# A change to a kernel

A Trainium2 kernel in Tile for eight cores. Each change is traced through the code before it is run; then its result is given, and at the end why.

## The inputs

From the reference program:

~~~python
kernel_name = 'mk_adj_resnorm_d4_adj_r2_d05767'
~~~

The reference program's inputs, by name, type and shape, before any split over the cores:

~~~text
x: bfloat16 [4096, 128]
adj: bfloat16 [4096, 4096]
L0_gnn_kernel: bfloat16 [128, 128]
L0_gnn_bias: bfloat16 [128]
L0_gnn_beta: bfloat16 [4096]
L1_gnn_W: bfloat16 [128, 256]
L1_gnn_b: bfloat16 [128]
L2_gnn_W: bfloat16 [128, 128]
L2_gnn_b: bfloat16 [128]
L2_gnn_gamma: bfloat16 [128]
L2_gnn_beta: bfloat16 [128]
L3_gnn_W_self: bfloat16 [128, 128]
L3_gnn_W_neigh: bfloat16 [128, 128]
~~~

## The kernel

This version passes the check below.

~~~python
from contextlib import ExitStack
import concourse.bass as bass
import concourse.tile as tile
from concourse import mybir
from concourse.masks import make_identity
BF = mybir.dt.bfloat16
F32 = mybir.dt.float32
ACT = mybir.ActivationFunctionType
ALU = mybir.AluOpType
AX = mybir.AxisListType
ENG = mybir.EngineType
R8 = ("core_a", "core_b", "hbm")
NQ = 4
NR = 8
EPS = 1e-5
SLOPE = 0.2
def input_shard_spec():
    return {"adj": (R8, None), "L0_gnn_beta": (R8,)}
def kernel(tc, ins, outs):
    nc = tc.nc
    with ExitStack() as st:
        st.enter_context(tc.manual_schedule(engines={ENG.PE, ENG.DVE, ENG.Activation}))
        body(nc, tc, ins, outs[0], st)
def body(nc, tc, ins, out, st):
    adj, x, beta0 = ins["adj"], ins["x"], ins["L0_gnn_beta"]
    cst = st.enter_context(tc.sbuf_pool(name="cst", bufs=1))
    big = st.enter_context(tc.sbuf_pool(name="big", bufs=1))
    wk = st.enter_context(tc.sbuf_pool(name="wk", bufs=3))
    pt = st.enter_context(tc.psum_pool(name="pt", bufs=2))
    pagg = st.enter_context(tc.psum_pool(name="pagg", bufs=1))
    py = st.enter_context(tc.psum_pool(name="py", bufs=2))
    xg = [[big.tile([128, NR, 128], BF, name=f"xg{l}_{q}") for q in range(NQ)] for l in range(1, 4)]
    xo = big.tile([128, NR, NQ, 128], BF, name="xo")
    stats_all = big.tile([128, NR, 9], F32, name="stats_all")
    adjT = [big.tile([128, NQ, 8, 128], BF, name=f"adjT{m}") for m in range(4)]
    def aT_chunk(q, k, r):
        return adjT[r // 2][:, q, (r % 2) * 4 + k, :]
    def aT_rows(k, r, p0, n):
        return adjT[r // 2][:, :, (r % 2) * 4 + k, p0:p0 + n].rearrange("j q p -> j p q")
    pieces = [(q, 0) for q in range(4)] + [(q, m) for m in (1, 2, 3) for q in range(3)] + [(3, m) for m in (1, 2, 3)]
    warm = cst.tile([128, 128], BF, name="warm")
    nc.vector.memset(warm[:], 0.0)
    eps_t = cst.tile([128, 1], F32, name="eps_t")
    nc.vector.memset(eps_t[:], EPS)
    row0 = cst.tile([128, 128], BF, name="row0")
    b1 = cst.tile([128, 128], BF, name="b1")
    for t in (row0, b1):
        nc.vector.memset(t[:], 0.0)
    nc.vector.memset(row0[0:1, :], 1.0)
    sq0 = cst.tile([128, 1], F32, name="sq0")
    nc.scalar.activation(out=sq0[:], in_=eps_t[:], func=ACT.Sqrt)
    ident = cst.tile([128, 128], BF, name="ident")
    make_identity(nc, ident[:])
    x_own = cst.tile([128, NQ, 128], BF, name="x_own")
    x_all = [big.tile([128, 2, NQ, 128], BF, name=f"x_all{m}") for m in range(4)]
    beta_c = cst.tile([128, NQ], BF, name="beta_c")
    bias_bc = cst.tile([128, 128], BF, name="bias_bc")
    gb = cst.tile([128, 3], BF, name="gb")
    adj_sb, wts = {}, {}
    adjv = adj.rearrange("(p q) j -> p q j", q=NQ)
    xv = x.rearrange("(r p q) f -> p r q f", p=128, q=NQ)
    def load(dst, src):
        nc.sync.dma_start(out=dst, in_=src)
    def load_adj(qs, ms):
        t = big.tile([128, len(qs), len(ms) * 1024], BF, name=f"adj{qs[0]}_{ms[0]}")
        src = adjv[:, qs[0]:qs[-1] + 1, ms[0] * 1024:(ms[-1] + 1) * 1024]
        parts = 2 if not adj_sb else 1
        for i in range(parts):
            cols = bass.ts(i, len(ms) * 1024 // parts)
            load(t[:, :, cols], src[:, :, cols])
        for i, q in enumerate(qs):
            for j, m in enumerate(ms):
                adj_sb[q, m] = t[:, i, bass.ts(j, 1024)]
    def load_x(m):
        load(x_all[m][:], xv[:, 2 * m:2 * m + 2])
    def load_w(nm):
        wts[nm] = cst.tile(list(ins[nm].shape), BF, name="w_" + nm)
        load(wts[nm][:], ins[nm][:, :])
    pid = nc.sync.partition_id()
    loaded = []
    for q, m in pieces:
        load_adj((q,), (m,))
        if m not in loaded and (q, m) != (0, 0):
            load_x(m)
            loaded.append(m)
        if (q, m) == (1, 1):
            load_w("L0_gnn_kernel")
        if (q, m) == (2, 2):
            load(x_own[:], x[bass.ds(pid * 512, 512), :].rearrange("(p q) f -> p q f", q=NQ))
            load(bias_bc[:], ins["L0_gnn_bias"][None, :].to_broadcast([128, 128]))
            load(beta_c[:], beta0.rearrange("(p q) -> p q", q=NQ))
    load_w("L1_gnn_W")
    load(b1[0:1, :], ins["L1_gnn_b"][None, :])
    load_w("L2_gnn_W")
    load_w("L3_gnn_W_self")
    load_w("L3_gnn_W_neigh")
    with nc.allow_non_contiguous_dma(reason="three 128-element vectors"):
        load(gb[:, 0:1], ins["L2_gnn_gamma"][:, None])
        load(gb[:, 1:2], ins["L2_gnn_beta"][:, None])
        load(gb[:, 2:3], ins["L2_gnn_b"][:, None])
    cc = st.enter_context(tc.collective(
        replica_groups=[list(range(8))],
        shared_outs=[t[:] for l in xg for t in l] + [xo[:]] + [stats_all[:]], sems=18))
    sems = cc.sems
    dcopy = lambda o, i: nc.vector.tensor_copy(out=o, in_=i)
    acopy = lambda o, i: nc.scalar.copy(out=o, in_=i)
    def transp(dst, src, eng, in_py=False):
        p = py.tile([128, 1024], BF, name="y") if in_py else pt.tile([128, 1024], BF, name="ptr")
        nc.tensor.transpose(p[:, :128], src, ident[:])
        eng(dst, p[:, :128])
    def keep_warm(n):
        p = pagg.tile([128, 128], F32, name="agg2")
        for i in range(n):
            nc.tensor.matmul(p[:], lhsT=warm[:], rhs=warm[:], start=True, stop=True)
    xa = [big.tile([128, 8, 130], BF, name=f"xa{m}") for m in range(4)]
    xa_own = cst.tile([128, NQ, 130], BF, name="xa_own")
    for t in xa + [xa_own]:
        nc.vector.memset(t[:, :, 128:129], 1.0)
    aN = [cst.tile([128, 128], BF, name=f"aN{q}")[:] for q in range(NQ)]
    sc = cst.tile([128, 2, NQ], F32, name="sc")
    scb = cst.tile([128, NQ, 2], F32, name="scb")
    deg = cst.tile([128, NQ], F32, name="deg")
    inv0 = cst.tile([128, NQ], F32, name="inv0")
    xb0 = [cst.tile([128, 128], F32, name=f"xb0_{q}")[:] for q in range(NQ)]
    dbeta = [cst.tile([128, 128], BF, name=f"dbeta{q}")[:] for q in range(NQ)]
    aT = [cst.tile([128, 128], BF, name=f"aT{q}")[:] for q in range(NQ)]
    xn = [[cst.tile([128, 128], BF, name=f"xn{l}_{q}")[:] for q in range(NQ)] for l in range(1, 4)]
    xn.append([cst.tile([128, 128], BF, name=f"xn4_{q}")[:] for q in range(NQ)])
    xT2 = cst.tile([128, 128, NQ], BF, name="xT2")
    xT = {1: [cst.tile([128, 128], BF, name=f"xT1_{q}")[:] for q in range(NQ)], 2: [xT2[:, :, q] for q in range(NQ)]}
    cen = cst.tile([128, 128], BF, name="cen")
    nm0 = cst.tile([128, NQ], F32, name="nm0")
    W0c = cst.tile([128, 128], BF, name="W0c")
    W0t = cst.tile([128, 128], BF, name="W0t")
    W1T = cst.tile([128, 2, 128], BF, name="W1T")
    W3c = [cst.tile([128, 128], BF, name=f"W3c{i}") for i in range(2)]
    def T(q, k, before=None):
        p = pt.tile([128, 1024], BF, name="ptr")
        av = adj_sb[q, k].rearrange("i (r p k) -> i r k p", p=128, k=4)
        for rr in range(2):
            for kk in range(4):
                nc.tensor.transpose(p[:, bass.ts(rr * 4 + kk, 128)], av[:, rr, kk], ident[:])
        if before:
            before()
        nc.vector.tensor_copy(out=adjT[k][:, q].rearrange("j c i -> j (c i)"), in_=p[:])
    ps = {}
    def augment(m):
        dcopy(xa[m][:, :, 0:128], x_all[m][:].rearrange("p r q f -> p (r q) f"))
    def A0(q, k):
        if k == 0:
            ps[0, q] = pagg.tile([128, 129], F32, name=f"agg{q}")
        for c in range(8):
            nc.tensor.matmul(ps[0, q][:], lhsT=aT_chunk(q, c % 4, 2 * k + c // 4), rhs=xa[k][:, c, 0:129], start=k == 0 and c == 0, stop=False)
        if k == 3:
            nc.tensor.matmul(ps[0, q][:], lhsT=dbeta[q], rhs=xa_own[:, q, 0:129], start=False, stop=True)
    def evac(l, q):
        acopy(aT[q], ps[l, q][:])
    def send(l, q):
        dst, s = xg[l - 1][q], sems[(l - 1) * 4 + q]
        cc.remote_dma_broadcast_einops(dst[:], xw2[q] if l == 2 else xn[l - 1][q], remote_sem=s, repeat="R p f -> S p R f")
        cc.wait_inc(s, 16, acquire=[dst[:]])
    t_, mv_, sd_ = {}, {}, {}
    bs_ = {}
    def ln_bs(l, q):
        bs_[l, q] = cst.tile([128, 6], F32, name=f"ln_s{l}_{q}")
        nc.vector.bn_stats(out=bs_[l, q][:], in_=t_[l, q][:])
    def ln_ba(l, q):
        mv_[l, q] = cst.tile([128, 2], F32, name=f"ln_mv{l}_{q}")
        nc.vector.bn_aggr(out=mv_[l, q][:], in_=bs_[l, q][:])
    def ln_stats(l, q):
        ln_bs(l, q)
        ln_ba(l, q)
    def ln_sd(l, q):
        sd_[l, q] = cst.tile([128, 1], F32, name=f"ln_sd{l}_{q}")
        if l == 1:
            nc.scalar.activation(out=sd_[l, q][:], in_=mv_[l, q][:, 1:2], func=ACT.Sqrt, bias=eps_t[:], scale=1.0)
        else:
            sq = wk.tile([128, 128], BF, name="ln_sq")
            ss = wk.tile([128, 1], F32, name="ln_ss")
            nc.scalar.activation(out=sq[:], in_=t_[l, q][:], func=ACT.Square, accum_out=ss[:])
            nc.scalar.activation(out=sd_[l, q][:], in_=ss[:], func=ACT.Sqrt, bias=eps_t[:], scale=1.0 / 128)
    def ln_out(l, q, eng=nc.vector):
        rs = sc[:, 0, q:q + 1] if l == 2 else cst.tile([128, 1], F32, name=f"ln_rs{l}_{q}")[:]
        nc.vector.reciprocal(out=rs, in_=sd_[l, q][:])
        if l == 1:
            eng.tensor_scalar(out=xn[l][q], in0=t_[l, q][:], scalar1=mv_[l, q][:, 0:1], scalar2=rs, op0=ALU.subtract, op1=ALU.mult)
        elif eng is nc.scalar:
            eng.mul(out=xn[l][q], in_=t_[l, q][:], mul=rs)
        else:
            eng.tensor_scalar(out=xn[l][q], in0=t_[l, q][:], scalar1=rs, scalar2=None, op0=ALU.mult)
    y_ = {}
    def new_y(l, q):
        y_[l, q] = py.tile([128, 128], F32, name="y")
        return y_[l, q]
    def new_t(l, q):
        t_[l, q] = cst.tile([128, 128], F32, name=f"t{l}_{q}")
        return t_[l, q]
    def deg_of(q):
        nc.vector.reciprocal(out=inv0[:, q:q + 1], in_=ps[0, q][:, 128:129])
    def y0(q):
        nc.tensor.matmul(new_y(0, q)[:], lhsT=aT[q], rhs=W0c[:], start=True, stop=True)
    def t0(q):
        deg_of(q)
        nc.vector.scalar_tensor_tensor(out=new_t(0, q)[:], in0=y_[0, q][:], scalar=inv0[:, q:q + 1], in1=xb0[q], op0=ALU.mult, op1=ALU.add)
    def ownT(l, q, eng=acopy):
        transp(xT[l][q], xn[l - 1][q], eng)
    def A(l, q, ks, rs=range(NR)):
        for k in ks:
            if (l, q) not in ps:
                ps[l, q] = pagg.tile([128, 128], F32, name=f"agg{q}")
                seen[l, q] = 0
            for r in rs:
                nc.tensor.matmul(ps[l, q][:], lhsT=xg[l - 1][k][:, r, :], rhs=aT_chunk(q, k, r),
                                 start=seen[l, q] == 0, stop=seen[l, q] == 31)
                seen[l, q] += 1
    seen = {}
    def own0(q):
        junk = wk.tile([128, 128], F32, name="junk")
        nc.scalar.activation(out=junk[:], in_=xb0[q], func=ACT.Copy, scale=-1.0 / 128, accum_out=nm0[:, q:q + 1])
    perm = cst.tile([128, NQ, 128], BF, name="perm")
    mask = cst.tile([128, 2, NQ], F32, name="mask")
    def make_perm():
        nc.gpsimd.tensor_copy(out=perm[:].rearrange("p b (a q) -> p (b a) q", q=NQ), in_=ident[:].unsqueeze(2).to_broadcast([128, 128, NQ]))
        for i in range(2):
            nc.vector.reduce_sum(out=mask[:, i], in_=ident[:].rearrange("p (g q) -> p q g", q=NQ), axis=AX.X)
    keep_warm(20)
    make_perm()
    first = [pieces.index((0, m)) for m in range(4)]
    def aN_of(q):
        acopy(aN[q], ps[0, q][:, 0:128])
    def aT_of(q):
        transp(aT[q], aN[q], acopy, in_py=True)
    for s in range(12):
        T(*pieces[s], (lambda: augment(first.index(s))) if s in first[1:] else None)
        if s == 0:
            augment(0)
        if s == 1:
            keep_warm(2)
        if s:
            A0(*pieces[s - 1])
        if s == 5:
            nc.vector.tensor_scalar(out=cen[:], in0=ident[:], scalar1=-1.0 / 128, scalar2=None, op0=ALU.add)
        if s == 8:
            transp(W0t[:], wts["L0_gnn_kernel"][:], acopy, in_py=True)
        if s == 9:
            p = py.tile([128, 128], F32, name="y")
            nc.tensor.matmul(p[:], lhsT=W0t[:], rhs=cen[:], start=True, stop=True)
            acopy(W0c[:], p[:])
        if s == 10:
            nc.gpsimd.tensor_copy(out=xa_own[:, :, 0:128], in_=x_own[:])
            for q in range(NQ):
                nc.gpsimd.tensor_add(out=xb0[q], in0=x_own[:, q], in1=bias_bc[:])
                own0(q)
            for q in range(NQ):
                nc.gpsimd.tensor_scalar(out=xb0[q], in0=xb0[q], scalar1=nm0[:, q:q + 1], scalar2=None, op0=ALU.add)
        if s >= 10:
            for q in (2 * s - 20, 2 * s - 19):
                nc.vector.tensor_scalar(out=dbeta[q], in0=ident[:], scalar1=beta_c[:, q:q + 1], scalar2=None, op0=ALU.mult)
    aN_of(0)
    T(2, 3)
    aT_of(0)
    A0(1, 3)
    y0(0)
    aN_of(1)
    def tail0(q):
        t0(q)
        ln_sd(0, q)
    T(3, 1, lambda: t0(0))
    aT_of(1)
    ln_sd(0, 0)
    A0(2, 3)
    y0(1)
    aN_of(2)
    def before32():
        t0(1)
        aT_of(2)
        ln_out(0, 0, nc.scalar)
        send(1, 0)
    T(3, 2, before32)
    ln_sd(0, 1)
    A0(3, 1)
    y0(2)
    def before33():
        t0(2)
        ln_out(0, 1, nc.scalar)
        send(1, 1)
    T(3, 3, before33)
    ln_sd(0, 2)
    A0(3, 2)
    A(1, 0, (0,))
    A0(3, 3)
    ln_out(0, 2, nc.scalar)
    send(1, 2)
    aN_of(3)
    A(1, 1, (0,))
    aT_of(3)
    A(1, 0, (1,), range(7))
    y0(3)
    A(1, 0, (1,), range(7, 8))
    t0(3)
    ln_sd(0, 3)
    ln_out(0, 3)
    send(1, 3)
    A(1, 1, (1,))
    A(1, 2, (0,))
    ownT(1, 0)
    W2c = cst.tile([128, 128], BF, name="W2c")
    p = py.tile([128, 128], F32, name="y")
    nc.tensor.matmul(p[:], lhsT=cen[:], rhs=wts["L2_gnn_W"][:], start=True, stop=True)
    acopy(W2c[:], p[:])
    A(1, 3, (0,))
    ownT(1, 1)
    A(1, 0, (2,))
    ownT(1, 2)
    for h in range(2):
        transp(W1T[:, h], wts["L1_gnn_W"][:, bass.ts(h, 128)], acopy, in_py=True)
    A(1, 1, (2,))
    ownT(1, 3)
    def y1(q):
        y = new_y(1, q)
        nc.tensor.matmul(y[:], lhsT=row0[:], rhs=b1[:], start=True, stop=False)
        nc.tensor.matmul(y[:], lhsT=xT[1][q], rhs=W1T[:, 0], start=False, stop=False)
        nc.tensor.matmul(y[:], lhsT=aT[q], rhs=W1T[:, 1], start=False, stop=True)
    xw2 = [cst.tile([128, 128], BF, name=f"xw2_{q}")[:] for q in range(NQ)]
    t1T = [cst.tile([128, 128], BF, name=f"t1T{q}")[:] for q in range(NQ)]
    def t1_T(q):
        transp(t1T[q], t_[1, q][:], acopy)
    def w2(q):
        nc.tensor.matmul(new_y(2, q)[:], lhsT=t1T[q], rhs=W2c[:], start=True, stop=True)
    def out1(q):
        rs = cst.tile([128, 1], F32, name=f"ln_rs1_{q}")
        nc.vector.reciprocal(out=rs[:], in_=sd_[1, q][:])
        nc.vector.tensor_scalar(out=xw2[q], in0=y_[2, q][:], scalar1=rs[:], scalar2=None, op0=ALU.mult)
        send(2, q)
        rs1[q] = rs
    rs1 = {}
    def xn2_of(q):
        nc.vector.tensor_scalar(out=xn[1][q], in0=t_[1, q][:], scalar1=mv_[1, q][:, 0:1], scalar2=rs1[q][:], op0=ALU.subtract, op1=ALU.mult)
    def t1(q):
        t_[1, q] = cst.tile([128, 128], BF, name=f"t1_{q}")
        nc.vector.scalar_tensor_tensor(out=t_[1, q][:], in0=y_[1, q][:], scalar=0.0, in1=xn[0][q], op0=ALU.max, op1=ALU.add)
    A(1, 0, (3,))
    evac(1, 0)
    A(1, 1, (3,))
    evac(1, 1)
    y1(0)
    t1(0)
    ln_stats(1, 0)
    A(1, 2, (1,))
    t1_T(0)
    ln_sd(1, 0)
    y1(1)
    t1(1)
    A(1, 2, (2,), range(6))
    w2(0)
    out1(0)
    A(1, 2, (2,), range(6, 8))
    t1_T(1)
    ln_stats(1, 1)
    xn2_of(0)
    A(1, 2, (3,))
    evac(1, 2)
    w2(1)
    ln_sd(1, 1)
    out1(1)
    A(1, 3, (1,))
    y1(2)
    t1(2)
    ln_stats(1, 2)
    xn2_of(1)
    A(1, 3, (2,))
    A(1, 3, (3,), range(5))
    t1_T(2)
    A(1, 3, (3,), range(5, 8))
    evac(1, 3)
    ln_sd(1, 2)
    A(2, 0, (0,), range(3))
    w2(2)
    out1(2)
    A(2, 0, (0,), range(3, 8))
    y1(3)
    t1(3)
    ln_stats(1, 3)
    xn2_of(2)
    A(2, 0, (1,))
    A(2, 1, (0,), range(4))
    t1_T(3)
    ln_sd(1, 3)
    A(2, 1, (0,), range(4, 8))
    A(2, 1, (1,), range(2))
    w2(3)
    out1(3)
    xn2_of(3)
    degc = cst.tile([128, NQ], F32, name="degc")
    nc.vector.reciprocal(out=deg[:], in_=inv0[:])
    nc.vector.tensor_sub(out=deg[:], in0=deg[:], in1=beta_c[:])
    nc.vector.tensor_scalar(out=degc[:], in0=deg[:], scalar1=1.0, scalar2=None, op0=ALU.max)
    nc.vector.reciprocal(out=sc[:, 1], in_=degc[:])
    ownT(2, 0)
    A(2, 1, (1,), range(2, 8))
    ownT(2, 1)
    A(2, 0, (2,))
    A(2, 1, (2,))
    ownT(2, 2)
    A(2, 2, (0, 1))
    ownT(2, 3)
    hs = wk.tile([128, 9], F32, name="hs")
    hs3 = wk.tile([128, 18], F32, name="hs3")
    hmv3 = wk.tile([128, 2], F32, name="hmv3")
    nc.vector.memset(hs[:, 0:1], 384.0)
    h_sb = cst.tile([128, 512], F32, name="h_sb")
    gam = cst.tile([128, 3], F32, name="gam")
    dcopy(gam[:, 0:1], gb[:, 0:1])
    nc.vector.tensor_scalar(out=gam[:, 1:2], in0=gb[:, 0:1], scalar1=-1.0, scalar2=None, op0=ALU.mult)
    nc.vector.tensor_mul(out=gam[:, 2:3], in0=gb[:, 0:1], in1=gb[:, 2:3])
    def h_of(q):
        nc.vector.bn_stats(out=hs[:, 3:9] if q == 3 else hs3[:, 6 * q:6 * q + 6], in_=ps[2, q][:])
        nc.scalar.activation(out=h_sb[:, bass.ts(q, 128)], in_=ps[2, q][:], func=ACT.Identity, scale=gam[:, 0:1], bias=gam[:, 2:3])
    A(2, 0, (3,))
    h_of(0)
    A(2, 1, (3,))
    h_of(1)
    A(2, 2, (2, 3))
    h_of(2)
    nc.vector.bn_aggr(out=hmv3[:], in_=hs3[:])
    dcopy(hs[:, 1:2], hmv3[:, 0:1])
    nc.vector.tensor_scalar(out=hs[:, 2:3], in0=hmv3[:, 1:2], scalar1=384.0, scalar2=None, op0=ALU.mult)
    A(2, 3, (0,))
    Wz = cst.tile([128, 128], BF, name="Wz")
    W3t = [cst.tile([128, 128], BF, name=f"W3t{i}") for i in range(2)]
    for i, nm in enumerate(("L3_gnn_W_self", "L3_gnn_W_neigh")):
        transp(W3t[i][:], wts[nm][:], acopy)
    A(2, 3, (1, 2, 3))
    h_of(3)
    cc.remote_dma_broadcast_einops(stats_all[:], hs[:], remote_sem=sems[16], repeat="R p f -> S p R f")
    cc.wait_inc(sems[16], 16, acquire=[stats_all[:]])
    keep_warm(12)
    for i in range(2):
        p = py.tile([128, 128], F32, name="y")
        nc.tensor.matmul(p[:], lhsT=W3t[i][:], rhs=cen[:], start=True, stop=True)
        acopy(W3c[i][:], p[:])
    pz = pagg.tile([128, 128], F32, name="agg1")
    nc.tensor.matmul(pz[:], lhsT=cen[:], rhs=W3c[0][:], start=True, stop=True)
    keep_warm(20)
    hmv = wk.tile([128, 2], F32, name="hmv")
    nc.vector.bn_aggr(out=hmv[:], in_=stats_all[:].rearrange("p r s -> p (r s)"))
    hmg = wk.tile([128, 1], F32, name="hmg")
    nc.vector.scalar_tensor_tensor(out=hmg[:], in0=hmv[:, 0:1], scalar=gb[:, 2:3], in1=gam[:, 1:2], op0=ALU.add, op1=ALU.mult)
    hsd = wk.tile([128, 1], F32, name="hsd")
    nc.scalar.activation(out=hsd[:], in_=hmv[:, 1:2], func=ACT.Sqrt, bias=eps_t[:], scale=1.0)
    acopy(Wz[:], pz[:])
    hrs = wk.tile([128, 1], F32, name="hrs")
    nc.vector.reciprocal(out=hrs[:], in_=hsd[:])
    hsh = wk.tile([128, 1], F32, name="hsh")
    nc.vector.scalar_tensor_tensor(out=hsh[:], in0=hmg[:], scalar=hrs[:], in1=gb[:, 1:2], op0=ALU.mult, op1=ALU.add)
    u = [cst.tile([128, 128], BF, name=f"u{q}") for q in range(NQ)]
    v = cst.tile([128, 128, NQ], BF, name="v")
    def bn_u(q):
        hq = h_sb[:, bass.ts(q, 128)]
        if q < 2:
            nc.vector.tensor_scalar(out=u[q][:], in0=hq, scalar1=hrs[:], scalar2=hsh[:], op0=ALU.mult, op1=ALU.add)
        else:
            nc.scalar.activation(out=u[q][:], in_=hq, func=ACT.Identity, bias=hsh[:], scale=hrs[:])
    def bn_v(q):
        nc.vector.scalar_tensor_tensor(out=v[:, :, q], in0=u[q][:], scalar=SLOPE, in1=u[q][:], op0=ALU.mult, op1=ALU.max)
        nc.tensor.matmul(t_[2, q], lhsT=v[:, :, q], rhs=cen[:], start=False, stop=True)
    for q in range(NQ):
        if q < 2:
            t_[2, q] = py.tile([128, 128], F32, name="y")[:]
        else:
            t_[2, q] = pt.tile([128, 1024], BF, name="ptr")[:, :256].bitcast(F32)
        nc.tensor.matmul(t_[2, q], lhsT=xT[2][q], rhs=cen[:], start=True, stop=False)
    bn_u(0)
    bn_u(2)
    bn_v(0)
    bn_u(1)
    bn_u(3)
    bn_v(1)
    bn_v(2)
    bn_v(3)
    zps = pagg.tile([128, 512], F32, name="agg3")
    for b in range(NQ):
        i = 0
        for w in (Wz, cen):
            for src in (xT2, v):
                nc.tensor.matmul(zps[:, bass.ts(b, 128)], lhsT=src[:, bass.ts(b, 32), :].rearrange("f p q -> f (p q)"), rhs=w[:], start=i == 0, stop=i == 3)
                i += 1
    keep_warm(12)
    for q in range(NQ):
        ln_sd(2, q)
        ln_out(2, q)
        send(3, q)
    z3 = [cst.tile([128, 128], F32, name=f"z3_{q}")[:] for q in range(NQ)]
    def z3_of(q):
        nc.vector.tensor_scalar(out=z3[q], in0=zps[:, bass.ts(q, 128)], scalar1=scb[:, q, 0:1], scalar2=None, op0=ALU.mult)
    def A3(b, ks, p0=0, n=32, bank=None):
        if ks[0] == 0:
            ps[3, b, p0] = pagg.tile([128, 4 * n], F32, name=bank or f"agg{b}")
        for k in ks:
            for r in range(NR):
                nc.tensor.matmul(ps[3, b, p0][:], lhsT=xg[2][k][:, r, :], rhs=aT_rows(k, r, 32 * b + p0, n),
                                 start=k == 0 and r == 0, stop=k == 3 and r == 7)
    def evac3(b):
        acopy(aT[b], ps[3, b, 0][:])
    def y3(q):
        nc.tensor.matmul(new_y(3, q)[:], lhsT=aT[q], rhs=W3c[1][:], start=True, stop=True)
    def t3(q):
        nc.vector.scalar_tensor_tensor(out=new_t(3, q)[:], in0=y_[3, q][:], scalar=scb[:, q, 1:2], in1=z3[q], op0=ALU.mult, op1=ALU.add)
    ov = out.rearrange("(r p q) f -> p r q f", p=128, q=NQ)
    def send_out(q, sem, p0=0, p1=128):
        rows = slice(32 * q + p0 // 4, 32 * q + p1 // 4)
        cc.remote_dma_broadcast_einops(xo[rows], xn[3][q][p0:p1, :], remote_sem=sem, repeat="R (a b) f -> S a R b f", sizes={"b": 4})
        cc.wait_inc(sem, 16, acquire=[xo[rows]])
    def store(p0, p1):
        nc.sync.dma_start(out=ov[p0:p1], in_=xo[p0:p1])
    A3(0, (0,))
    A3(1, (0,))
    A3(0, (1,))
    A3(1, (1,))
    schl = wk.tile([128, 2, 2, NQ], BF, name="schl")
    dcopy(schl[:, :, 0], sc[:])
    nc.vector.tensor_tensor(out=schl[:, :, 1], in0=sc[:], in1=schl[:, :, 0], op=ALU.subtract)
    sp = pagg.tile([128, NQ * 2, 2 * NQ], F32, name="agg2")
    for b in range(NQ):
        nc.tensor.matmul(sp[:, 2 * b:2 * b + 2].rearrange("p s q -> p (s q)"), lhsT=perm[:, b], rhs=schl[:].rearrange("p s h q -> p (s h q)"), start=True, stop=True)
    spm = wk.tile([128, NQ * 2, 2 * NQ], F32, name="spm")
    nc.vector.tensor_tensor(out=spm[:], in0=sp[:], in1=mask[:].rearrange("p h q -> p (h q)").unsqueeze(1).to_broadcast([128, NQ * 2, 2 * NQ]), op=ALU.mult)
    nc.vector.reduce_sum(out=scb[:].rearrange("p b s -> p (b s)"), in_=spm[:], axis=AX.X)
    for q in range(NQ):
        z3_of(q)
    A3(0, (2,))
    A3(1, (2,))
    A3(0, (3,))
    evac3(0)
    A3(1, (3,))
    evac3(1)
    y3(0)
    t3(0)
    ln_sd(3, 0)
    A3(2, (0,))
    y3(1)
    t3(1)
    ln_sd(3, 1)
    ln_out(3, 0)
    send_out(0, sems[12])
    store(0, 32)
    ln_out(3, 1)
    send_out(1, sems[13])
    store(32, 64)
    A3(2, (1, 2, 3))
    evac3(2)
    def A3h(h, ks):
        A3(3, ks, 16 * h, 16, ("agg3", "agg0")[h])
    def evac_h(h):
        (dcopy if h else acopy)(aT[3][:, bass.ts(h, 64)], ps[3, 3, 16 * h][:])
    y3h, t3h = {}, {}
    def y3_h(h):
        y3h[h] = py.tile([128, 128], F32, name="y")
        nc.tensor.matmul(y3h[h][bass.ts(h, 64), :], lhsT=aT[3][:, bass.ts(h, 64)], rhs=W3c[1][:], start=True, stop=True)
    def tail_h(h, between=None):
        rows = bass.ts(h, 64)
        t = cst.tile([128, 128], F32, name=f"t3h{h}")
        nc.vector.scalar_tensor_tensor(out=t[rows, :], in0=y3h[h][rows, :], scalar=scb[rows, 3, 1:2], in1=z3[3][rows, :], op0=ALU.mult, op1=ALU.add)
        if between:
            between()
        sq = cst.tile([128, 128], BF, name=f"sq3h{h}")
        ss = cst.tile([128, 3], F32, name=f"ss3h{h}")
        nc.scalar.activation(out=sq[rows, :], in_=t[rows, :], func=ACT.Square, accum_out=ss[rows, 0:1])
        nc.scalar.activation(out=ss[rows, 1:2], in_=ss[rows, 0:1], func=ACT.Sqrt, bias=eps_t[rows, :], scale=1.0 / 128)
        nc.vector.reciprocal(out=ss[rows, 2:3], in_=ss[rows, 1:2])
        nc.vector.tensor_scalar(out=xn[3][3][rows, :], in0=t[rows, :], scalar1=ss[rows, 2:3], scalar2=None, op0=ALU.mult)
    A3h(0, (0, 1))
    y3(2)
    t3(2)
    ln_sd(3, 2)
    ln_out(3, 2)
    send_out(2, sems[14])
    A3h(0, (2, 3))
    evac_h(0)
    A3h(1, (0, 1))
    y3_h(0)
    A3h(1, (2, 3))
    tail_h(0, lambda: evac_h(1))
    send_out(3, sems[15], 0, 64)
    store(64, 112)
    y3_h(1)
    tail_h(1)
    send_out(3, sems[17], 64, 128)
    store(112, 128)
~~~

## The check

Each version is built for the chip and then run in the instruction-level simulator with its race detector on. The run must end, and the outputs must be finite and agree with the reference within bounds. A version can fail by a data race, a semaphore race, a deadlock, NaN or inf, wrong values, a read of memory that it has not written, or a refusal by the build. The simulator fills memory that was never written with NaN and refuses most reads of bytes that still belong to an earlier tile. Tile gives a tile its slot at its first write; tiles of one tag take their slots in the order in which the code first writes them, while other ready work may be reordered; a deadlock over slots is found when the kernel is built.

## Change 1, to the kernel above

~~~diff
--- before.py
+++ after.py
@@ -85,7 +85,7 @@
             loaded.append(m)
         if (q, m) == (1, 1):
             load_w("L0_gnn_kernel")
-        if (q, m) == (2, 2):
+        if (q, m) == (1, 3):
             load(x_own[:], x[bass.ds(pid * 512, 512), :].rearrange("(p q) f -> p q f", q=NQ))
             load(bias_bc[:], ins["L0_gnn_bias"][None, :].to_broadcast([128, 128]))
             load(beta_c[:], beta0.rearrange("(p q) -> p q", q=NQ))
@@ -248,13 +248,14 @@
             acopy(W0c[:], p[:])
         if s == 10:
             nc.gpsimd.tensor_copy(out=xa_own[:, :, 0:128], in_=x_own[:])
+            for i in range(NQ + 2):
+                if i < NQ:
+                    nc.gpsimd.tensor_add(out=xb0[i], in0=x_own[:, i], in1=bias_bc[:])
+                    own0(i)
+                if i >= 2:
+                    nc.gpsimd.tensor_scalar(out=xb0[i - 2], in0=xb0[i - 2], scalar1=nm0[:, i - 2:i - 1], scalar2=None, op0=ALU.add)
+        if s == 11:
             for q in range(NQ):
-                nc.gpsimd.tensor_add(out=xb0[q], in0=x_own[:, q], in1=bias_bc[:])
-                own0(q)
-            for q in range(NQ):
-                nc.gpsimd.tensor_scalar(out=xb0[q], in0=xb0[q], scalar1=nm0[:, q:q + 1], scalar2=None, op0=ALU.add)
-        if s >= 10:
-            for q in (2 * s - 20, 2 * s - 19):
                 nc.vector.tensor_scalar(out=dbeta[q], in0=ident[:], scalar1=beta_c[:, q:q + 1], scalar2=None, op0=ALU.mult)
     aN_of(0)
     T(2, 3)
@@ -274,7 +275,7 @@
     def before32():
         t0(1)
         aT_of(2)
-        ln_out(0, 0, nc.scalar)
+        ln_out(0, 0)
         send(1, 0)
     T(3, 2, before32)
     ln_sd(0, 1)
@@ -287,8 +288,8 @@
     T(3, 3, before33)
     ln_sd(0, 2)
     A0(3, 2)
+    A0(3, 3)
     A(1, 0, (0,))
-    A0(3, 3)
     ln_out(0, 2, nc.scalar)
     send(1, 2)
     aN_of(3)
~~~

### Trace

**Step 1. The diff, hunk by hunk.**
- Hunk 1: the loads of `x_own`, `bias_bc` and `beta_c` on the sync queue move from piece `(2, 2)` to piece `(1, 3)`. The tiles are `cst`, bufs=1.
- Hunk 2a: at `s == 10` two gpsimd loops over `xb0` become one skewed loop of `NQ + 2` trips. It touches `xb0[0..3]`, `nm0` and the `wk` tag `junk`.
- Hunk 2b: the `dbeta[0]` and `dbeta[1]` writes on VectorE move. The guard `if s >= 10:` with `for q in (2 * s - 20, 2 * s - 19)` becomes `if s == 11:` with `for q in range(NQ)`.
- Hunk 3: `ln_out(0, 0, nc.scalar)` becomes `ln_out(0, 0)`, so VectorE writes `xn[0][0]`.
- Hunk 4: `A0(3, 3)` and `A(1, 0, (0,))` swap. The PSUM tags are `agg3` and `agg0`.

**Step 2. The piece order.** `pieces` is (0,0) (1,0) (2,0) (3,0) at indices 0 to 3. Then come (0,1) (1,1) (2,1) at 4 to 6, (0,2) (1,2) (2,2) at 7 to 9, (0,3) (1,3) (2,3) at 10 to 12, and (3,1) (3,2) (3,3) at 13 to 15. So `first` is [0, 4, 7, 10], and the main loop `for s in range(12)` ends at s = 11.

**Step 3. Hunk 1: do the later loads starve a reader or close a cycle?** Index 9 becomes index 11, so three DMAs are issued two adjacency pieces later. Each destination is its own bufs=1 tile under its own name, so no load waits for a slot release. All loads are traced before any compute. Every reader of the three tiles (gpsimd at s = 10, VectorE for `dbeta`) follows the write in the code, so its data wait is generated. `pid` is taken before the loop. The readers merely start later; no wait points backward.

**Step 4. Hunk 2a: the skewed loop by hand.**
- i = 0: `tensor_add` writes `xb0[0]` and `own0(0)` reads it, writing `nm0[:, 0:1]` by `accum_out`.
- i = 1: the same for 1.
- i = 2: `xb0[2]` and `own0(2)`, then `xb0[0]` += `nm0[:, 0:1]`, since `i - 2` = 0 and `i - 1` = 1.
- i = 3: `xb0[3]` and `own0(3)`, then `xb0[1]` with `nm0[:, 1:2]`.
- i = 4 and i = 5: the add is skipped by `if i < NQ`; `xb0[2]` and `xb0[3]` take `nm0[:, 2:3]` and `nm0[:, 3:4]`.

Each in-place add is traced after the ScalarE read of the same `xb0`, so both the write-after-read and the read of `nm0` are ordered. `junk` still has four allocations over three slots, written only by ScalarE and read by nobody. Operands are SBUF only, which suits GpSimd, as PSUM is barred to it. The sums are the same as before.

**Step 5. Hunk 2b: who reads `dbeta[q]` first?** The only reader is in `A0`:
`if k == 3: nc.tensor.matmul(ps[0, q][:], lhsT=dbeta[q], rhs=xa_own[:, q, 0:129], start=False, stop=True)`.
The calls with k = 3 are `A0(0, 3)`, `A0(1, 3)`, `A0(2, 3)` and `A0(3, 3)`. Inside the loop the call is `A0(*pieces[s - 1])`.
- First trips: s = 1 gives (0,0), k = 0, no `dbeta`.
- Middle: s = 6 gives (1,1), k = 1, none.
- s = 10 gives `pieces[9]` = (2,2), k = 2, none.
- Last: s = 11 gives `pieces[10]` = (0,3), so k = 3 and `dbeta[0]` is read.

**Step 6. Where does the write stand against that read?** In trip s = 11 the body runs `T(*pieces[11], ...)`, then `if s: A0(*pieces[s - 1])`, and only further down `if s == 11:` with the four `tensor_scalar` writes to `dbeta`. So the matmul on `dbeta[0]` is traced before the first write of `dbeta[0]`. Before the change, s = 10 gave q = 0 and 1 from `(2 * s - 20, 2 * s - 19)`, one trip ahead of that read.

**Step 7. Does any other line fill `dbeta[0]` earlier?** `dbeta` is made by `cst.tile([128, 128], BF, name=f"dbeta{q}")[:]`, with no memset. The memsets cover `warm`, `eps_t`, `row0`, `b1`, column 128 of `xa` and `xa_own`, and `hs[:, 0:1]`. None is `dbeta`. No other instruction names it as an output.

**Step 8. Could scheduling put the write first anyway?** PE and DVE are in `manual_schedule`, so they keep the code's order. Dependencies come from the order in which accesses are traced: the read precedes the write, so the recorded edge is write-after-read and makes the VectorE write follow the matmul. No edge makes the matmul wait for the write. Even the slot of `dbeta0` is given only at its first write, which comes later than the read. The matmul therefore takes memory that holds nothing of this tile. This is certain on every schedule.

**Step 9. The other three `dbeta`.** `A0(1, 3)`, `A0(2, 3)` and `A0(3, 3)` all come after the loop, so `dbeta[1..3]` are written before they are read. Only q = 0 is hit.

**Step 10. Hunk 3.** `ln_out(0, 0)` on VectorE takes the last branch, `tensor_scalar` with `scalar1=rs`, an fp32 [128, 1] SBUF operand, and a BF output. `ln_sd(0, 0)` is issued earlier, after `T(3, 1, ...)`, so `sd_[0, 0]` exists. In `before32` VectorE runs `t0(1)`, the reciprocal, the multiply and then the `adjT[2]` copy; `t0(1)` needs `y0(1)`, which PE issued before `T(3, 2)`. No cycle appears, and the value equals the ScalarE multiply.

**Step 11. Hunk 4.** `A0(3, 3)` needs `adjT[3][:, 3]`, copied by the VectorE step of `T(3, 3)`, and `dbeta[3]`, both earlier in the code. It closes `ps[0, 3]` in `agg3`. `A(1, 0, (0,))` opens a new `agg0` tile, a separate bank; the old one is read by `aN_of(0)` and `deg_of(0)`, both earlier. The broadcast wait for `xg[0][0]` now merely falls after more local work.

**Step 12. Weighing.** Hunks 1, 2a, 3 and 4 close. Hunk 2b moves the first write of `dbeta[0]` behind its reader `A0(0, 3)` in trip s = 11. The expected failure is a read of a tile never written; a NaN reaching `ps[0, 0]`, or a build stop over a slot not yet given, would be later or alternative faces of the same fault. The forecast is a failure by an unwritten read.

Verdict before the run: it reads memory that it has not written, or goes out of bounds (chance of passing: 2 in 100).

### Result

The version read memory that it had not written, or went out of bounds.

~~~text
concourse.bass_interp.WorkerFailure: Worker process crashed during simulation: 1 (exit code 1), 2 (exit code 1), 3 (exit code 1), 4 (exit code 1), 5 (exit code 1), 6 (exit code 1), 7 (exit code 1), 8 (exit code 1)
Worker 1 raised RuntimeError: Attempt to read data for sbuf tensor dbeta0_237 (id: 76) accessed memory that's uninitialized
(The other workers' errors are in this exception's `raised`, and on stderr.)
~~~

## Trying a fix

Step 6 found it. In the message, `dbeta0_237` (id 76), read by worker 1, is the tile `dbeta0`, which `A0(0, 3)` reads before the writes under `if s == 11:`. The write of `dbeta[0]` must precede that call; trip 10 keeps all four together.

~~~diff
--- before.py
+++ after.py
@@ -255,5 +255,5 @@
                 if i >= 2:
                     nc.gpsimd.tensor_scalar(out=xb0[i - 2], in0=xb0[i - 2], scalar1=nm0[:, i - 2:i - 1], scalar2=None, op0=ALU.add)
-        if s == 11:
+        if s == 10:
             for q in range(NQ):
                 nc.vector.tensor_scalar(out=dbeta[q], in0=ident[:], scalar1=beta_c[:, q:q + 1], scalar2=None, op0=ALU.mult)
~~~

All four `dbeta` writes now stand in trip 10, before `A0(0, 3)` in trip 11, so the matmul gets a data wait. They need `ident` and `beta_c`, whose load waits for no compute, so VectorE cannot close a cycle there. The bufs=1 tiles add no space. The remaining risk is a fault hidden in the `xb0` loop, the VectorE `ln_out(0, 0)` or the swapped matmuls; the traced orders show none, so a pass is likely. Chance of passing: 94 in 100.

The patched version passed the check.

The run confirms that ordering the writes ahead of `A0(0, 3)` removes the failure, and that hunks 1, 2a, 3 and 4 pass together; no run tested one alone. The patched version was not run on a chip. The patch cures the fault and keeps the four writes grouped. It gives up their place in trip 11. Directly before `A0(*pieces[s - 1])` in trip 11 is another place to mend (not run).

## Why change 1 failed

The deciding rule, that unwritten memory may as a rule not be read, comes from the check and the message; the order comes from the code. In the passing kernel, `if s >= 10:` wrote q = 0 and 1 at s = 10, one trip before that read.

A chip would be harmed too (not run): the matmul would load whatever SBUF held in place of diag(beta), so aggregate 0 would be wrong.

The trace in hindsight. Steps 5 to 8 decided it, and they hold. Step 9's limit to `dbeta[0]` agrees with the message. Step 3 counts rightly, and three loads move. Its sentence "All loads are traced before any compute" is too broad, since the memsets of `warm`, `eps_t`, `row0` and `b1`, the `sq0` activation and `make_identity` stand above the loads; its conclusion needs only that the three loads stand above every reader of their tiles, and they do. Its list of readers also leaves out `nc.vector.tensor_sub(out=deg[:], in0=deg[:], in1=beta_c[:])`, which reads `beta_c` far below the loop and so changes nothing. The result settles the doubt in step 12 between a build stop and a read: it was the read, in simulation. The patched version leaves hunks 1, 2a, 3 and 4 as they were and passes, which supports the closing of steps 3, 4, 10 and 11.

To carry over. When a write moves to a later trip of an unrolled loop, work out which trip first reads each element and whether the write stands above that read inside the trip, since Tile takes its dependencies from the traced order and makes no read wait for a write traced afterwards, under a manual schedule or not.
